# Pool-engine planing of x in the steady-state loop: semaphore thresholds before the planing copy and before the edge copies

A Trainium2 kernel in raw Bass, reviewed for correctness before it was run.

## The reference

~~~python
import numpy as np
import jax
import jax.numpy as jnp
def _softmax(x, axis=-1):
    return jax.nn.softmax(x, axis=axis)
def _gelu(x):
    return jax.nn.gelu(x, approximate=True)
def _silu(x):
    return jax.nn.silu(x)
def _sigmoid(x):
    return jax.nn.sigmoid(x)
def _layernorm(x, axis=-1, eps=1e-05):
    m = jnp.mean(x, axis=axis, keepdims=True)
    v = jnp.var(x, axis=axis, keepdims=True)
    return (x - m) / jnp.sqrt(v + eps)
def _scatter_add(tgt, idx, src, axis=0):
    return tgt.at[idx].add(src)
def _segment_sum(src, seg, n):
    return jax.ops.segment_sum(src, seg, n)
kernel_name = 'mk_cond_resid_d4_seqx_r2_5446cb'
def setup_inputs(seed: int=0):
    np.random.seed(seed)
    _w = jnp.asarray
    def _rec_inputs():
        import jax
        import jax.numpy as jnp
        _rk = jax.random.key(seed)
        x = -0.000125 + 0.9999 * jax.random.normal(jax.random.fold_in(_rk, 1), (32, 128, 2048), jnp.float32)
        _lenS = 128 - jax.random.randint(jax.random.fold_in(_rk, 7), (32,), 0, max(1, 128 // 4) + 1, jnp.int32)
        _lenS2 = 128 - jax.random.randint(jax.random.fold_in(_rk, 8), (32,), 0, max(1, 128 // 4) + 1, jnp.int32)
        cond_128 = 0.0061147 + 1.02565 * jax.random.normal(jax.random.fold_in(_rk, 11), (32, 128), jnp.float32)
        fside_S_0 = -0.022604 + 0.987366 * jax.random.normal(jax.random.fold_in(_rk, 12), (128,), jnp.float32)
        return (x, cond_128, fside_S_0)
    x, cond_128, fside_S_0 = _rec_inputs()
    def _L0_cond_setup():
        import jax, jax.numpy as jnp
        import numpy as np
        from jax import lax
        N, C_IN, L = (32, 128, 2048)
        C_OUT, K, GROUPS = (128, 9, 4)
        C_DIM, PAD, STRIDE = (128, 4, 1)
        key = jax.random.key(seed)
        k1, k2, k3, k4, k5 = jax.random.split(key, 5)
        x = jax.random.normal(k1, (N, C_IN, L), dtype=jnp.float32)
        c = jax.random.normal(k2, (N, C_DIM), dtype=jnp.float32)
        weight = jax.random.normal(k3, (C_OUT, C_IN // GROUPS, K), dtype=jnp.float32)
        c_weight = jax.random.normal(k4, (C_OUT, C_DIM), dtype=jnp.float32)
        bias = jax.random.normal(k5, (C_OUT,), dtype=jnp.float32)
        return {'x': x, 'c': c, 'weight': weight, 'c_weight': c_weight, 'bias': bias}
    _L0_cond_all = _L0_cond_setup()
    _L0_cond_in = {k: v for k, v in _L0_cond_all.items() if k in ('weight', 'c_weight')}
    del _L0_cond_all
    def _L1_cond_setup():
        import jax, jax.numpy as jnp
        import numpy as np
        K = 8
        T = 1.0
        D_EMBD = 128
        IN_C = 128
        OUT_C = 128
        BS = 32
        H = 2048
        HID = 128
        key = jax.random.key(seed)
        ks = jax.random.split(key, 10)
        s = lambda fan_in: 1.0 / np.sqrt(fan_in)
        return {'x': jax.random.normal(ks[0], (BS, IN_C, H), dtype=jnp.float32), 'embedding': jax.random.normal(ks[1], (BS, D_EMBD), dtype=jnp.float32), 'W0': jax.random.normal(ks[2], (D_EMBD, HID), dtype=jnp.float32) * s(D_EMBD), 'b0': jnp.zeros((HID,), dtype=jnp.float32), 'W1': jax.random.normal(ks[3], (HID, HID), dtype=jnp.float32) * s(HID), 'b1': jnp.zeros((HID,), dtype=jnp.float32), 'W2': jax.random.normal(ks[4], (HID, K), dtype=jnp.float32) * s(HID), 'b2': jnp.zeros((K,), dtype=jnp.float32), 'weight': jax.random.normal(ks[5], (K, OUT_C, IN_C, 1), dtype=jnp.float32) * s(IN_C), 'bias_k': jax.random.normal(ks[6], (K, OUT_C), dtype=jnp.float32) * 0.1}
    _L1_cond_all = _L1_cond_setup()
    _L1_cond_in = {k: v for k, v in _L1_cond_all.items() if k in ('W0', 'b0', 'W1', 'b1', 'W2', 'b2', 'weight', 'bias_k')}
    del _L1_cond_all
    def _L2_cond_setup():
        import jax, jax.numpy as jnp
        import numpy as np
        K = 8
        T = 1.0
        D_EMBD = 128
        IN_C = 128
        OUT_C = 128
        BS = 32
        H = 2048
        HID = 128
        key = jax.random.key(seed)
        ks = jax.random.split(key, 10)
        s = lambda fan_in: 1.0 / np.sqrt(fan_in)
        return {'x': jax.random.normal(ks[0], (BS, IN_C, H), dtype=jnp.float32), 'embedding': jax.random.normal(ks[1], (BS, D_EMBD), dtype=jnp.float32), 'W0': jax.random.normal(ks[2], (D_EMBD, HID), dtype=jnp.float32) * s(D_EMBD), 'b0': jnp.zeros((HID,), dtype=jnp.float32), 'W1': jax.random.normal(ks[3], (HID, HID), dtype=jnp.float32) * s(HID), 'b1': jnp.zeros((HID,), dtype=jnp.float32), 'W2': jax.random.normal(ks[4], (HID, K), dtype=jnp.float32) * s(HID), 'b2': jnp.zeros((K,), dtype=jnp.float32), 'weight': jax.random.normal(ks[5], (K, OUT_C, IN_C, 1), dtype=jnp.float32) * s(IN_C), 'bias_k': jax.random.normal(ks[6], (K, OUT_C), dtype=jnp.float32) * 0.1}
    _L2_cond_all = _L2_cond_setup()
    _L2_cond_in = {k: v for k, v in _L2_cond_all.items() if k in ('W0', 'b0', 'W1', 'b1', 'W2', 'b2', 'weight', 'bias_k')}
    del _L2_cond_all
    def _L3_cond_setup():
        import jax, jax.numpy as jnp
        import numpy as np
        from jax import lax
        N, C_IN, L = (32, 128, 2048)
        C_OUT, K, GROUPS = (128, 9, 4)
        C_DIM, PAD, STRIDE = (128, 4, 1)
        key = jax.random.key(seed)
        k1, k2, k3, k4, k5 = jax.random.split(key, 5)
        x = jax.random.normal(k1, (N, C_IN, L), dtype=jnp.float32)
        c = jax.random.normal(k2, (N, C_DIM), dtype=jnp.float32)
        weight = jax.random.normal(k3, (C_OUT, C_IN // GROUPS, K), dtype=jnp.float32)
        c_weight = jax.random.normal(k4, (C_OUT, C_DIM), dtype=jnp.float32)
        bias = jax.random.normal(k5, (C_OUT,), dtype=jnp.float32)
        return {'x': x, 'c': c, 'weight': weight, 'c_weight': c_weight, 'bias': bias}
    _L3_cond_all = _L3_cond_setup()
    _L3_cond_in = {k: v for k, v in _L3_cond_all.items() if k in ('weight', 'c_weight')}
    del _L3_cond_all
    return {'x': x, 'cond_128': cond_128, 'fside_S_0': fside_S_0, 'L0_cond_weight': _L0_cond_in['weight'], 'L0_cond_c_weight': _L0_cond_in['c_weight'], 'L1_cond_W0': _L1_cond_in['W0'], 'L1_cond_b0': _L1_cond_in['b0'], 'L1_cond_W1': _L1_cond_in['W1'], 'L1_cond_b1': _L1_cond_in['b1'], 'L1_cond_W2': _L1_cond_in['W2'], 'L1_cond_b2': _L1_cond_in['b2'], 'L1_cond_weight': _L1_cond_in['weight'], 'L1_cond_bias_k': _L1_cond_in['bias_k'], 'L2_cond_W0': _L2_cond_in['W0'], 'L2_cond_b0': _L2_cond_in['b0'], 'L2_cond_W1': _L2_cond_in['W1'], 'L2_cond_b1': _L2_cond_in['b1'], 'L2_cond_W2': _L2_cond_in['W2'], 'L2_cond_b2': _L2_cond_in['b2'], 'L2_cond_weight': _L2_cond_in['weight'], 'L2_cond_bias_k': _L2_cond_in['bias_k'], 'L3_cond_weight': _L3_cond_in['weight'], 'L3_cond_c_weight': _L3_cond_in['c_weight']}
def reference(x, cond_128, fside_S_0, L0_cond_weight, L0_cond_c_weight, L1_cond_W0, L1_cond_b0, L1_cond_W1, L1_cond_b1, L1_cond_W2, L1_cond_b2, L1_cond_weight, L1_cond_bias_k, L2_cond_W0, L2_cond_b0, L2_cond_W1, L2_cond_b1, L2_cond_W2, L2_cond_b2, L2_cond_weight, L2_cond_bias_k, L3_cond_weight, L3_cond_c_weight):
    import jax
    import jax.numpy as jnp
    def _L0_cond_ref(x, c, weight, c_weight, bias):
        import jax, jax.numpy as jnp
        import numpy as np
        from jax import lax
        N, C_IN, L = (32, 128, 2048)
        C_OUT, K, GROUPS = (128, 9, 4)
        C_DIM, PAD, STRIDE = (128, 4, 1)
        out = lax.conv_general_dilated(x, weight, window_strides=(STRIDE,), padding=[(PAD, PAD)], dimension_numbers=('NCH', 'OIH', 'NCH'), feature_group_count=GROUPS)
        ctx = jnp.einsum('nd,od->no', c, c_weight)
        out = out + ctx[:, :, None] + bias[None, :, None]
        return out
    def _L1_cond_ref(x, embedding, W0, b0, W1, b1, W2, b2, weight, bias_k):
        import jax, jax.numpy as jnp
        import numpy as np
        K = 8
        T = 1.0
        D_EMBD = 128
        IN_C = 128
        OUT_C = 128
        BS = 32
        H = 2048
        HID = 128
        h = jax.nn.gelu(embedding @ W0 + b0, approximate=False)
        h = jax.nn.gelu(h @ W1 + b1, approximate=False)
        att = jax.nn.softmax((h @ W2 + b2) / T, axis=-1)
        agg_w = jnp.einsum('bk,koi->boi', att, weight[..., 0])
        agg_b = att @ bias_k
        out = jnp.einsum('boi,bih->boh', agg_w, x) + agg_b[:, :, None]
        return out
    def _L2_cond_ref(x, embedding, W0, b0, W1, b1, W2, b2, weight, bias_k):
        import jax, jax.numpy as jnp
        import numpy as np
        K = 8
        T = 1.0
        D_EMBD = 128
        IN_C = 128
        OUT_C = 128
        BS = 32
        H = 2048
        HID = 128
        h = jax.nn.gelu(embedding @ W0 + b0, approximate=False)
        h = jax.nn.gelu(h @ W1 + b1, approximate=False)
        att = jax.nn.softmax((h @ W2 + b2) / T, axis=-1)
        agg_w = jnp.einsum('bk,koi->boi', att, weight[..., 0])
        agg_b = att @ bias_k
        out = jnp.einsum('boi,bih->boh', agg_w, x) + agg_b[:, :, None]
        return out
    def _L3_cond_ref(x, c, weight, c_weight, bias):
        import jax, jax.numpy as jnp
        import numpy as np
        from jax import lax
        N, C_IN, L = (32, 128, 2048)
        C_OUT, K, GROUPS = (128, 9, 4)
        C_DIM, PAD, STRIDE = (128, 4, 1)
        out = lax.conv_general_dilated(x, weight, window_strides=(STRIDE,), padding=[(PAD, PAD)], dimension_numbers=('NCH', 'OIH', 'NCH'), feature_group_count=GROUPS)
        ctx = jnp.einsum('nd,od->no', c, c_weight)
        out = out + ctx[:, :, None] + bias[None, :, None]
        return out
    x = x + _L0_cond_ref(x, cond_128, L0_cond_weight, L0_cond_c_weight, fside_S_0)
    x = x + _L1_cond_ref(x, cond_128, L1_cond_W0, L1_cond_b0, L1_cond_W1, L1_cond_b1, L1_cond_W2, L1_cond_b2, L1_cond_weight, L1_cond_bias_k)
    x = x + _L2_cond_ref(x, cond_128, L2_cond_W0, L2_cond_b0, L2_cond_W1, L2_cond_b1, L2_cond_W2, L2_cond_b2, L2_cond_weight, L2_cond_bias_k)
    x = x + _L3_cond_ref(x, cond_128, L3_cond_weight, L3_cond_c_weight, fside_S_0)
    return x
_drawn_inputs = setup_inputs
def setup_inputs(seed=0):
    import zlib
    import numpy as np
    out = dict(_drawn_inputs(seed))
    spreads = {'L1_cond_b0': (0.0, 0.699),
     'L1_cond_b1': (0.0, 0.491),
     'L1_cond_b2': (0.0, 0.386),
     'L2_cond_b0': (0.0, 0.746),
     'L2_cond_b1': (0.0, 0.38),
     'L2_cond_b2': (0.0, 0.436)}
    factors = {'L1_cond_bias_k': 38.07, 'L2_cond_bias_k': 40.526}
    for name, (base, spread) in spreads.items():
        noise = np.random.default_rng([zlib.crc32(name.encode()), seed]).standard_normal(out[name].shape)
        drawn = base * np.exp(spread * noise) if base else spread * noise
        out[name] = jnp.asarray(drawn.astype(out[name].dtype))
    for name, factor in factors.items():
        out[name] = (out[name] * factor).astype(out[name].dtype)
    return out
~~~

## The kernel before

This version deadlocked:

~~~text
DeadlockException: Deadlock detected!
simulate(): machine quiescent with 15 timeline(s) still parked — deadlock:
  core 0 I-1212: parked on SemWait { wait: SyncWait { sync_type: semaphore, id: 170, ant_name: Some("conv0_done"), wait_mode: sem_ge_imm, wait_value: Some(13), wait_reg: None }, receive_overhead_ns: 8 }
  core 0 I-1214: parked on DeviceAcquire { device: Engine { engine: Activation, component: WAIT_STAGE }, role: OTHER, parts: DeviceParts { mask: 65535, mode: 0 } }
  core 0 I-1216: parked on DeviceAcquire { device: Engine { engine: Activation, component: WAIT_STAGE }, role: OTHER, parts: DeviceParts { mask: 65535, mode: 0 } }
  core 0 I-1218: parked on DeviceAcquire { device: Engine { engine: Activation, component: WAIT_STAGE }, role: OTHER, parts: DeviceParts { mask: 65535, mode: 0 } }
  core 0 I-1220: parked on DeviceAcquire { device: Engine { engine: Activation, component: WAIT_STAGE }, role: OTHER, parts: DeviceParts { mask: 65535, mode: 0 } }
  core 0 I-2595: parked on SemWait { wait: SyncWait { sync_type: semaphore, id: 171, ant_name: Some("y_hi_done"), wait_mode: sem_ge_imm, wait_value: Some(13), wait_reg: None }, receive_overhead_ns: 7 }
  core 0 I-2597: parked on DeviceAcquire { device: Engine { engine: DVE, component: WAIT_STAGE }, role: OTHER, parts: DeviceParts { mask: 65535, mode: 0 } }
  core 0 I-2599: parked on DeviceAcquire { device: Engine { engine: DVE, component: WAIT_STAGE }, role: OTHER, parts: DeviceParts { mask: 65535, mode: 0 } }
[cut]
~~~

Parts that the change does not touch are left out, as marked.

~~~python
from contextlib import ExitStack
import concourse.bass as bass
from concourse import mybir
F32 = mybir.dt.float32
F32R = mybir.dt.float32r
ALU = mybir.AluOpType
ACT = mybir.ActivationFunctionType
AX = mybir.AxisListType
N, C, L = 32, 128, 2048
G = 4
GC = C // G
TAPS, PAD = 9, 4
PH = C // GC
S = L // PH
BLK = 64
ROWS = S // BLK
ROW = (ROWS + 2) * BLK
PLAIN = 1
SHIFTS = TAPS + PH - 1
TURNS = 3 * SHIFTS
ORDER = [*range(PH, 2 * PH), *range(PH), *range(2 * PH, SHIFTS)]
WHOLE = [*range(PH, 2 * PH), PH - 1, 2 * PH]
PARTIAL = PH - 1
FIRST_MIXED = 2
K = 8
D = 128
DMA = 16
RELAY = G * DMA
SQ = 32
RUNS = 4
FINE = 5
ATT = 2 * K
BIAS = 2 * G + 1
MIXED = K + 1
SAMPLES = N // G
PLANED = 2
def conditioned_residual_kernel(nc, x, cond, side, conv0_w, ctx0_w, mix1, mix2, conv3_w, ctx3_w, out):
    ctx = ExitStack()
    with ctx:
        def sb(name, shape, dt=F32):
            return ctx.enter_context(nc.sbuf_tensor(name, shape, dt))
        def sem(name):
            return ctx.enter_context(nc.semaphore(name))
# ... lines 44 to 107 left out
        ps = ctx.enter_context(nc.psum_tensor("ps", [C, 8, 512], F32))
# ... lines 109 to 162 left out
        x1_planed = sem("x1_planed")
        x_planed = sem("x_planed")
        x_hi_done = sem("x_hi_done")
        x_full_edged = sem("x_full_edged")
        x_hi_edged = sem("x_hi_edged")
        x_lo_edged = sem("x_lo_edged")
        x_lo_done = sem("x_lo_done")
        conv0_done = sem("conv0_done")
        y_hi_done = sem("y_hi_done")
        y_lo_done = sem("y_lo_done")
        mats_step = sem("mats_step")
        mats_hi_done = sem("mats_hi_done")
        mats_lo_done = sem("mats_lo_done")
        prod_done = sem("prod_done")
        prod_summed = sem("prod_summed")
        prod_hi_done = sem("prod_hi_done")
        prod_lo_done = sem("prod_lo_done")
        first_hi = sem("first_hi")
        first_hi_pool = sem("first_hi_pool")
        first_lo = sem("first_lo")
        first_lo_pool = sem("first_lo_pool")
        mix_w_spread = [sem(f"mix_w_spread{i}") for i in range(2)]
        mix_done = sem("mix_done")
        z_hi_done = sem("z_hi_done")
        z_lo_done = sem("z_lo_done")
        z_edged = sem("z_edged")
        plain_ends = sem("plain_ends")
        far_zeroed = sem("far_zeroed")
        conv3_done = sem("conv3_done")
        out_act = sem("out_act")
        out_dve = sem("out_dve")
        out_relaid = sem("out_relaid")
        out_woven = sem("out_woven")
        halves_woven = sem("halves_woven")
        last_conv_done = [sem(f"last_conv_done{h}") for h in range(2)]
        last_evac = [sem(f"last_evac{h}") for h in range(2)]
        last_turned = [sem(f"last_turned{h}") for h in range(2)]
        last_runs = [sem(f"last_runs{h}") for h in range(2)]
        last_biased = [sem(f"last_biased{h}") for h in range(2)]
        woven_stored = sem("woven_stored")
        out_stored = [sem(f"out_stored{i}") for i in range(2)]
        block = ctx.enter_context(nc.Block())
        def wait(eng, s, value):
            if not isinstance(value, int) or value > 0:
                eng.wait_ge(s, value)
        class Step:
            def __init__(self, half, parity):
                self.half, self.parity, self.i = half, parity, 2 * half + parity
            def has(self, d):
                return not isinstance(self.half, int) or 0 <= self.i + d < N
            def at(self, i):
                return isinstance(self.half, int) and self.i == i
            def par(self, d):
                return (self.parity + d) % 2
            def pair(self, d):
                return self.half + (self.parity + d) // 2
        LOOP = (2, (N - 4) // 2)
        ALL = [Step(i // 2, i % 2) for i in range(N + 1)]
        def bank(t, d):
            return G * t.par(d)
        def fine(t, d):
            return t.has(d) and not (isinstance(t.half, int) and t.i + d < FINE)
        def prod_at(t, d):
            if t.at(-d):
                return ps[:, 6:7, 384:512]
            if t.at(1 - d):
                return ps[:, 0:1, 0:C]
            return ps[:, bank(t, d - 1):bank(t, d - 1) + G, 0:2 * C if fine(t, d) else C]
        def planes(buf, s):
            return buf[:, PH * s.start:PH * s.stop].rearrange("c (s p) -> c p s", p=PH)
        def half(h):
            return slice(h * S // 2, (h + 1) * S // 2)
        def rows_half(buf, h):
            return buf.rearrange("c p (a b) -> c p a b", a=ROWS)[:, :, :, h * BLK // 2:(h + 1) * BLK // 2]
        def x_half(buf, h):
            return buf[:, h * L // 2:(h + 1) * L // 2].rearrange("c (b a p) -> c p a b", p=PH, a=ROWS)
        def plain(t, d):
            return isinstance(t.half, int) and (t.i + d < PLAIN or t.i + d == N - 1)
        def home(t, d):
            return slice(1, S + 1) if plain(t, d) else slice(BLK, BLK + S)
        def edges(buf, above=slice(0, PH), below=slice(0, PH)):
            v = buf[:, :, :].rearrange("c p (a b) -> c p a b", b=BLK)
            return ((v[:, above, 0, 1:BLK], v[:, above, ROWS, 0:BLK - 1]),
                    (v[:, below, ROWS + 1, 0:BLK - 1], v[:, below, 1, 1:BLK]))
        def mixed(t, d):
            return not isinstance(t.half, int) or t.i + d >= FIRST_MIXED
        def split_edges(t, d, buf):
            return edges(buf, slice(PH - 1, PH), slice(0, 1)) if mixed(t, d) else edges(buf)
        def full_edges(buf):
            return edges(buf, slice(0, PARTIAL), slice(1, PH))
        def x_order(t, d, buf):
            return buf.rearrange("c (s p) -> c p s", p=PH) if plain(t, d) else \
                buf.rearrange("c (b a p) -> c p a b", p=PH, a=ROWS)
        def row_order(t, d, buf):
            return buf if plain(t, d) else buf.rearrange("c p (a b) -> c p a b", a=ROWS)
        z_last = (x_hi[0], x_lo[0])
        def z_home(t, d):
            return z_last if t.at(N - 1 - d) else (z_hi, z_lo)
        HALF = S // 2
        last_taps = x_in[0][:, 0:4 * HALF].rearrange("c (h g s) -> c h g s", h=2, g=2)
        last_mid = x_in[1][:, :].rearrange("c (h g s) -> c h g s", h=2, g=G)
        last_out = x_full[0][:, :, :].rearrange("c p s -> c (p s)")[:, 0:L].rearrange("c (h g s) -> c h g s", h=2, g=G)
        def blocks(mid):
            return mid.rearrange("c (p o b) -> c b o p", p=PH, o=SQ // PH)
        def columns_of(mid):
            return mid.rearrange("c (p r j) -> c j p r", p=PH, r=SQ)
        def positions(run):
            return run.rearrange("c (j s p) -> c j p s", s=SQ, p=PH)
        def last_bank(h):
            return G * (1 - h)
        def phase_columns(w, l, p):
            view = w[l][:, p:p + TAPS, :]
            return view[:, :, GC * p:GC * p + GC] if l == 0 else view[:, :, p:C:PH]
        def rows(r):
            return slice(GC * r, GC * r + GC)
        def first_part(p, h):
            return mix_w[0][rows(p), :, h, :].bitcast(F32), prod[:, h, :].bitcast(F32)
        def spreads(t, d):
            return RELAY * (t.pair(d) + t.par(d))
        @block.sync
        def _(sp):
            def load_x(t, d):
                b = t.i + d
                if isinstance(b, int) and b - 2 < PLANED:
                    wait(sp, x_lo_done, b - 1)
                else:
                    sp.wait_ge(x_planed, b - 1 - PLANED)
                sp.dma_start(x_in[t.par(d)][:, :], x[b]).then_inc(x_loaded[t.par(d)], DMA)
            def relay_out(t, d, phases=range(PH)):
                b = t.i + d
                sp.wait_ge(out_act, 2 * (b + 1))
                sp.wait_ge(out_dve, 2 * (b + 1))
                wait(sp, out_woven, b)
                for p in phases:
                    sp.dma_start(out_planes[:, p, :], out_taps[p:C:PH, :, :]).then_inc(out_relaid, DMA)
            def store(t, d):
                b = t.i + d
                sp.wait_ge(out_woven, b + 1)
                sp.dma_start(out[b].rearrange("(g o) x -> o g x", g=G), out_sb[t.par(d)][:, :]).then_inc(out_stored[t.par(d)], DMA)
            def spread_first():
                sp.wait_ge(prod_hi_done, 1)
                for p in range(2):
                    sp.dma_start(*first_part(p, 0)).then_inc(first_hi, DMA)
                sp.wait_ge(prod_lo_done, 1)
                for p in range(2):
                    sp.dma_start(*first_part(p, 1)).then_inc(first_lo, DMA)
            def spread_mix_w(t, d):
                b = t.i + d
                sp.wait_ge(prod_hi_done, b + 1)
                sp.wait_ge(prod_lo_done, b + 1)
                wait(sp, mix_done, PH * (b - 1))
                for p in range(PH):
                    sp.dma_start(mix_w[t.par(d)][rows(p), :, :, :].rearrange("o g h z -> o g (h z)").bitcast(F32),
                                 prod[:, :, :].rearrange("m h z -> m (h z)").bitcast(F32))\
                      .then_inc(mix_w_spread[t.par(d)], DMA)
            def one(t):
                if t.has(-2):
                    relay_out(t, -2)
                if t.has(3):
                    load_x(t, 3)
                if t.at(2):
                    spread_mix_w(t, 0)
                if t.has(-2):
                    store(t, -2)
                if t.has(1) and not t.at(1):
                    spread_mix_w(t, 1)
            for h in range(2):
                sp.dma_start(x_in[0][:, h * L // 2:(h + 1) * L // 2], x[0, :, h * L // 2:(h + 1) * L // 2])\
                  .then_inc(x0_halves[h], DMA)
            for l, m in enumerate((mix1, mix2)):
                sp.dma_start(mlp_w[l][0], m[0]).then_inc(hidden_w_in[0], DMA)
            sp.dma_start(mlp_rows[4:5, :], side.rearrange("(a c) -> a c", a=1)).then_inc(mlp_rows_in, DMA)
            for l, m in enumerate((mix1, mix2)):
                sp.dma_start(mlp_w[l][1], m[2]).then_inc(hidden_w_in[1], DMA)
            for l, w in enumerate((ctx0_w, ctx3_w)):
                sp.dma_start(ctx_in[l], w).then_inc(ctx_w_in[l], DMA)
            sp.dma_start(conv_in[1], conv3_w).then_inc(conv_w_in[1], DMA)
            sp.dma_start(mix2_in, mix2[6].rearrange("k o i -> o k i")).then_inc(mix2_arrived, DMA)
            sp.dma_start(mix1_w[:, :, :], mix1[6].rearrange("k o i -> o k i")).then_inc(mix1_arrived, DMA)
            sp.dma_start(x_in[1][:, :], x[1]).then_inc(x_loaded[1], DMA)
            zero = Step(0, 0)
            spread_first()
            load_x(zero, 2)
            load_x(zero, 3)
            spread_mix_w(zero, 1)
            for t in ALL[1:N]:
                one(t)
            relay_out(ALL[N], -2, range(2))
            def store_group(h, g):
                if g >= 2:
                    sp.wait_ge(last_runs[h], g + 1)
                else:
                    sp.wait_ge(last_biased[h], g + 1)
                sp.dma_start(out[N - 1, rows(g), h * L // 2:(h + 1) * L // 2].rearrange("o (i x) -> o i x", i=RUNS),
                             last_out[:, h, g, :]).then_inc(out_stored[1], DMA)
            store_group(0, 2)
            store_group(0, 3)
            store_group(0, 0)
            store_group(0, 1)
            for g in range(G - 1):
                store_group(1, g)
            sp.wait_ge(out_stored[0], DMA * (N // 2 - 1))
            sp.wait_ge(woven_stored, 2 * DMA)
            sp.wait_ge(out_stored[1], DMA * (N // 2 - 1 + 2 * G))
        @block.gpsimd
        def _(pool):
            def plane_x(t, d):
                b = t.i + d
                pool.wait_ge(x_loaded[t.par(d)], DMA * (t.pair(d) + t.par(d)))
                pool.wait_ge(x_lo_done, b)
                pool.wait_ge(x_hi_done, b)
                pool.wait_ge(conv0_done, G * b)
                x = x_full[t.par(d)]
                pool.tensor_copy(row_order(t, d, x[:, :, home(t, d)]), x_order(t, d, x_in[t.par(d)][:, :])).then_inc(x_planed, 1)
                if not plain(t, d):
                    pool.wait_ge(x_planed, b + d + 1 - PLANED)
                    for o, i in full_edges(x):
                        last = pool.tensor_copy(o, i)
                    last.then_inc(x_full_edged, 1)
            def weave_out(t, d):
                b = t.i + d
                pool.wait_ge(out_relaid, RELAY * (b + 1))
                if b + 3 < N:
                    if fine(t, 1):
                        pool.wait_ge(mats_lo_done, 2 * (b + 3 - FINE + 1))
                    else:
                        pool.wait_ge(mats_step, 2 * K * (b + 4))
                wait(pool, out_stored[t.par(d)], DMA * t.pair(d))
                pool.tensor_copy(x_order(t, d, out_sb[t.par(d)][:, :]), row_order(t, d, out_planes[:, :, :]))\
                    .then_inc(out_woven, 1)
            def first_planes(t, d):
                pool.wait_ge(x_loaded[t.par(d)], DMA * (t.pair(d) + t.par(d)))
                pool.wait_ge(x_hi_done, 2)
                pool.wait_ge(x_lo_done, 2)
                for h in range(2):
                    if h == 0:
                        pool.wait_ge(z_hi_done, 1)
                    else:
                        pool.wait_ge(y_hi_done, G + 1)
                        pool.wait_ge(prod_lo_done, 2)
                    last = pool.tensor_copy(rows_half(x_full[t.par(d)][:, :, home(t, d)], h), x_half(x_in[t.par(d)], h))
                last.then_inc(x_planed, 1)
                pool.wait_ge(x_planed, 1)
                for o, i in full_edges(x_full[t.par(d)]):
                    last = pool.tensor_copy(o, i)
                last.then_inc(x_full_edged, 1)
            def one(t):
                if t.has(1):
                    plane_x(t, 1)
                if t.has(-2):
                    weave_out(t, -2)
            pool.memset(y_hi[:, 0, :].bitcast(F32), 0.0).then_inc(zeros_done, 1)
            pool.memset(ident[:, :], 0.0).then_inc(ident_step, 1)
            pool.wait_ge(ident_step, 1)
            pool.affine_select(out=ident[:, :], in_=ident[:, :], compare_op=ALU.not_equal, fill=1.0, base=0,
                               pattern=[[-1, C]], channel_multiplier=1).then_inc(ident_step, 1)
            pool.memset(ones[:, :], 1.0).then_inc(ident_step, 1)
            for w in (taps_hi[0], taps_lo[0]):
                pool.memset(w[:, 0:PH - 1, :].bitcast(F32), 0.0).then_inc(taps_zeroed[0], 1)
                pool.memset(w[:, TAPS:SHIFTS, :].bitcast(F32), 0.0).then_inc(taps_zeroed[0], 1)
            for buf in x_hi + x_lo + [z_hi, z_lo]:
                pool.memset(buf[:, :, 0:S + 2:S + 1].bitcast(F32), 0.0).then_inc(halo_done, 1)
            pool.memset(key_pair[:, K:2 * K], 0.0).then_inc(key_zeroed, 1)
            pool.memset(att_block, 0.0).then_inc(att_padded, 1)
            for n, m in enumerate((mix1, mix2)):
                pool.dma_start(key_w[n], m[4]).then_inc(key_w_in, DMA)
                pool.dma_start(key_b[:, K * n:K * n + K], m[5].rearrange("(a k) -> a k", a=1)).then_inc(key_b_in, DMA)
            for l, m in enumerate((mix1, mix2)):
                pool.dma_start(bias_k[K * l:K * l + K, :], m[7]).then_inc(bias_k_in, DMA)
            def spread_first():
                pool.wait_ge(prod_hi_done, 1)
                pool.dma_start(*first_part(PH - 1, 0)).then_inc(first_hi_pool, DMA)
                pool.wait_ge(prod_lo_done, 1)
                for p in range(2, PH):
                    pool.dma_start(*first_part(p, 1)).then_inc(first_lo_pool, DMA)
            def end_rows(i):
                pool.wait_ge(conv0_done, G * (i + 1))
                for buf in (x_hi[i % 2], x_lo[i % 2]):
                    pool.memset(buf[:, :, S + 1:S + 2].bitcast(F32), 0.0).then_inc(plain_ends, 1)
                if i == N - 3:
                    pool.memset(x_full[i % 2][:, :, S + 1:S + 2], 0.0).then_inc(plain_ends, 1)
            def store_woven(h):
                pool.wait_ge(halves_woven, h + 1)
                pool.dma_start(out[N - 2, :, h * L // 2:(h + 1) * L // 2].rearrange("(g o) x -> o g x", g=G),
                               out_sb[0][:, h * L // 2:(h + 1) * L // 2]).then_inc(woven_stored, DMA)
            for buf in x_hi + x_lo + [z_hi, z_lo]:
                pool.memset(buf[:, :, ROW - 1:ROW].bitcast(F32), 0.0).then_inc(far_zeroed, 1)
            for buf in x_full:
                pool.memset(buf[:, :, 0:ROW:ROW - 1], 0.0).then_inc(far_zeroed, 1)
            spread_first()
            first_planes(ALL[1], 1)
            for t in ALL[2:N]:
                if t.i >= N - 2:
                    end_rows(t.i - 1)
                one(t)
            store_woven(0)
            store_woven(1)
        HALOS = 6
        FAR = 8
        @block.scalar
        def _(act):
            def high_x(t, d):
                b, p = t.i + d, t.par(d)
                act.wait_ge(x_planed, b + 1 - PLANED)
                act.wait_ge(conv0_done, G * (b - 1))
                act.activation(x_hi[p][:, :, home(t, d)], x_full[p][:, :, home(t, d)], ACT.Copy).then_inc(x_hi_done, 1)
                if not plain(t, d):
                    act.wait_ge(x_hi_done, b + 1)
                    for o, i in split_edges(t, d, x_hi[p]):
                        last = act.activation(o, i.bitcast(F32), ACT.Copy)
                    last.then_inc(x_hi_edged, 1)
            def edges_low_x(t, d):
                b, p = t.i + d, t.par(d)
                act.wait_ge(x_lo_done, b + 1)
                for o, i in split_edges(t, d, x_lo[p]):
                    last = act.activation(o, i.bitcast(F32), ACT.Copy)
                last.then_inc(x_lo_edged, 1)
            def edges_z(t):
                for z, done in ((z_hi, z_hi_done), (z_lo, z_lo_done)):
                    act.wait_ge(done, 2 * (t.i + 1))
                    for o, i in edges(z):
                        last = act.activation(o, i.bitcast(F32), ACT.Copy)
                last.then_inc(z_edged, 1)
            def plane_x1(h):
                act.wait_ge(x_loaded[1], DMA)
                act.activation(rows_half(x_full[1][:, :, BLK:BLK + S], h), x_half(x_in[1], h), ACT.Copy).then_inc(x1_planed, 1)
            def high_x1():
                act.wait_ge(x1_planed, 2)
                act.activation(x_hi[1][:, :, BLK:BLK + S], x_full[1][:, :, BLK:BLK + S], ACT.Copy).then_inc(x_hi_done, 1)
                act.wait_ge(x_hi_done, 2)
                for o, i in edges(x_hi[1]):
                    last = act.activation(o, i.bitcast(F32), ACT.Copy)
                last.then_inc(x_hi_edged, 1)
            def high_y(t):
                b = t.i
                for g in range(G):
                    act.wait_ge(conv0_done, G * b + g + 1)
                    act.activation(y_hi[:, g, :], ps[:, bank(t, 0) + g, :], ACT.Identity,
                                   bias=bias_tab[:, b, g:g + 1]).then_inc(y_hi_done, 1)
            def high_z(t):
                b = t.i
                if t.at(0):
                    act.wait_ge(bias_tab_done, 3)
                for h in range(2):
                    act.wait_ge(mix_done, PH * b + 2 * h + 2)
                    k = bank(t, 0) + 2 * h
                    act.activation(z_home(t, 0)[0][:, 2 * h:2 * h + 2, home(t, 0)], ps[:, k:k + 2, :], ACT.Identity,
                                   bias=bias_tab[:, b, 2 * G:BIAS]).then_inc(z_hi_done, 1)
            def evac_out(t, d):
                b = t.i + d
                wait(act, out_relaid, RELAY * b)
                for g in range(2):
                    act.wait_ge(conv3_done, G * b + g + 1)
                    act.activation(out_taps[:, g, :], ps[:, bank(t, d) + g, :], ACT.Identity,
                                   bias=bias_tab[:, b, G + g:G + g + 1]).then_inc(out_act, 1)
            def taps_high(l, p):
                act.wait_ge(taps_zeroed[l], 4)
                act.wait_ge(taps_raw_step[l], 2)
                act.activation(phase_columns(taps_hi, l, p), taps_raw[l][:, :, :], ACT.Copy)\
                   .then_inc(taps_hi_done[l], 1)
            def spread_first():
                act.wait_ge(prod_hi_done, 1)
                act.dma_start(*first_part(2, 0)).then_inc(first_hi, DMA)
            def gelus(m):
                act.wait_ge(hidden_psum, m + 1)
                act.wait_ge(mlp_cols_done, 1)
                for l in range(2):
                    o, h = hid[l][m], ps[:, 6, 64 + 32 * (2 * m + l):96 + 32 * (2 * m + l)]
                    if m == 1:
                        o = o.rearrange("c (a n) -> c a n", a=G)
                        h = h.rearrange("c (a n) -> c a n", a=1).to_broadcast([C, G, N])
                    act.activation(o, h, ACT.Gelu, bias=mlp_b[l][m]).then_inc(hidden_done, 1)
            def mix2_transposed(h):
                act.wait_ge(mix2T_psum, h + 1)
                act.activation(mix2_wT[:, 4 * h:4 * h + 4, :].rearrange("i k o -> i (k o)"), ps[:, 4 + h, :],
                               ACT.Copy).then_inc(mix2T_done, 1)
            def high_mats(t, d):
                b = t.i + d
                act.wait_ge(prod_done, G * b)
                for n, (hi, mat) in enumerate(((mat1_hi[:, :], mat1), (mat2T_parts[:, 0, :], mat2T))):
                    act.wait_ge(mats_step, 2 * K * b + 2 * (K - 1) + n + 1)
                    act.activation(hi, mat[:, :], ACT.Copy).then_inc(mats_hi_done, 1)
            def one(t):
                if fine(t, 1):
                    high_mats(t, 1)
                if t.has(0):
                    high_y(t)
                if t.has(1):
                    high_x(t, 1)
                if t.at(N - 1):
                    high_z(t)
                    evac_out(t, -1)
                else:
                    evac_out(t, -1)
                    if t.at(1):
                        high_z(t)
                    if not plain(t, 1):
                        edges_low_x(t, 1)
                    if not t.at(1):
                        high_z(t)
                    if not plain(t, 0):
                        edges_z(t)
            def relay_last():
                act.wait_ge(out_act, 2 * (N - 1))
                act.wait_ge(out_dve, 2 * (N - 1))
                act.wait_ge(out_woven, N - 2)
                for p in range(2, PH):
                    act.dma_start(out_planes[:, p, :], out_taps[p:C:PH, :, :]).then_inc(out_relaid, DMA)
            def evac_last(h):
                for g in range(2, G):
                    act.wait_ge(last_conv_done[h], g + 1)
                    act.activation(last_taps[:, h, g - 2, :], ps[:, last_bank(h) + g, 0:HALF], ACT.Identity,
                                   bias=bias_tab[:, N - 1, G + g:G + g + 1]).then_inc(last_evac[h], 1)
            def bias_last():
                for g in range(2):
                    act.wait_ge(last_runs[1], g + 1)
# ... lines 579 to 880 left out
        def _(pe):
# ... lines 882 to 908 left out
            def conv0_mixed(t, middle=None):
# ... lines 910 to 922 left out
                if not plain(t, 0):
                    pe.wait_ge(x_full_edged, b + 1 - PLANED)
                pe.wait_ge(x_lo_done, b + 1)
                whole_turns(bank(t, 0), 0, hi, lo, [(2, d) for d in near], step, False)
# ... lines 927 to 929 left out
                if middle:
                    middle()
                partial_turns(bank(t, 0), 0, full, conv0_done, step)
            def conv0(t, turns=range(TURNS)):
                b = t.i
# ... lines 935 to 938 left out
                for low in (False, True):
# ... lines 940 to 944 left out
                    x = (x_hi[t.par(0)], x_lo[t.par(0)])
                    conv_turns(bank(t, 0), 0, *x, conv0_done, inside, 1 if plain(t, 0) else BLK)
                    if across:
                        if t.at(PLAIN):
                            pe.wait_ge(far_zeroed, FAR)
                        pe.wait_ge(x_lo_edged if low else x_hi_edged, b + 1 - PLAIN)
                        conv_turns(bank(t, 0), 0, *x, conv0_done, across, BLK)
            def conv3(t, d, turns=range(TURNS)):
                b = t.i + d
# ... lines 954 to 1026 left out
            MID = TURNS // 2
            LATER = 20
# ... lines 1029 to 1164 left out
_INS = ['x', 'cond_128', 'fside_S_0', 'L0_cond_weight', 'L0_cond_c_weight',
# ... lines 1166 to 1168 left out
def kernel(**inputs):
# ... lines 1170 to 1175 left out
    for name in _INS:
# ... lines 1177 to 1180 left out
        a[name] = nc.dram_tensor(f"in_{name}", v.shape, _mybir.dt.from_np(v.dtype), kind="ExternalInput").ap()
    out = nc.dram_tensor("out", (N, C, L), F32, kind="ExternalOutput").ap()
# ... lines 1183 to 1188 left out
~~~

## The change

From sample 2 on, the Pool engine rearranges each sample of x from `x_in` into phase planes in the double-buffered `x_full`, then, except for the plain sample 31, copies the wrapped edge rows that the partial turns of the first convolution read. The change restates two thresholds in `plane_x` in terms of the sample being planed, `b = t.i + d`. The planing copy now waits for the convolution that last read the same `x_full` buffer, sample `b - 2`. The edge copies wait for the planing copy of sample `b` itself.

~~~diff
--- before.py
+++ after.py
@@ -370,13 +370,13 @@
                 b = t.i + d
                 pool.wait_ge(x_loaded[t.par(d)], DMA * (t.pair(d) + t.par(d)))
                 pool.wait_ge(x_lo_done, b)
                 pool.wait_ge(x_hi_done, b)
-                pool.wait_ge(conv0_done, G * b)
+                pool.wait_ge(conv0_done, G * (b - 1))
                 x = x_full[t.par(d)]
                 pool.tensor_copy(row_order(t, d, x[:, :, home(t, d)]), x_order(t, d, x_in[t.par(d)][:, :])).then_inc(x_planed, 1)
                 if not plain(t, d):
-                    pool.wait_ge(x_planed, b + d + 1 - PLANED)
+                    pool.wait_ge(x_planed, b + 1 - PLANED)
                     for o, i in full_edges(x):
                         last = pool.tensor_copy(o, i)
                     last.then_inc(x_full_edged, 1)
             def weave_out(t, d):
~~~

## The check

The check is the build for the chip, then a run in the instruction-level simulator with its race detector on. The run must end, and the outputs must be finite and agree with the reference within bounds. The ways it can end:

A. it passes
B. a data race: two accesses to the same memory (SBUF, PSUM or DRAM) that nothing orders, a PSUM bank conflict among them
C. a semaphore race: a wait that different increments can meet, or an increment or clear that is not ordered with a wait and can change what the wait sees
D. deadlock or hang: instructions wait on each other for ever, whether the build finds the cycle, the simulator stops, or the run times out
E. NaN or inf turns up in an output or on the way
F. wrong values: finite, but they differ from the reference by more than the check allows
G. a read of memory that was never written or still holds another tile's data, or an access out of bounds
H. the build refuses the kernel: no space, an operand or instruction that the hardware rules do not allow, or a check of the builder such as low-precision accumulation
I. the chip stops the program with an error

## The review, before the run

**The old stall.** `x_planed` counts from sample 2, because `PLANED = 2`. After sample `b` is planed it holds `b - 1`. The old wait with `d = 1` asked for `b`. At `b = 3` Pool needed 3 and had produced 2, and only Pool increments this semaphore.

`x_full_edged` therefore stayed at 1, while `conv0_mixed` for sample 3 needs `b + 1 - PLANED` = 2. That matches ACT parked on `conv0_done >= 13` and DVE on `y_hi_done >= 13`. ACT had already passed `high_x` for sample 3, so `x_planed` had reached 2. The new wait asks for 2, and the self-wait is gone.

**`x_full` reuse, the riskiest part.** The looser wait is `conv0_done >= G * (b - 1)`, meaning samples 0 to `b - 2` are finished. There are two buffers chosen by parity, so planing `b` overwrites sample `b - 2`. Its readers are:
- PE partial turns of conv0 `b - 2`, covered exactly. At `b = 3` the value is 8, and at `b = 31` it is 120.
- ACT `high_x` and the DVE low split, covered by `x_hi_done >= b` and `x_lo_done >= b`, one sample more than needed.
- Pool's edge copies of `b - 2`. PE waits for `x_full_edged` before the partial turns of that convolution, so `conv0_done` implies them.

`high_y` takes y from PSUM plus a bias, so the residual does not appear to read `x_full` later. The hidden DVE code cannot be checked for this.

**Edge rows.** `full_edges` writes planes 0–2 of row 0 and planes 1–3 of row 9. Shifts 0–2 and 9–11 read these, and the remaining shifts are in `WHOLE`. The old readers are covered by the same conv0 wait. The new source data is covered by the corrected `x_planed` wait. The corner columns 0 and 639 are zeroed under `far_zeroed`, whose eight increments match `FAR = 8`.

**`x_full_edged` counts.** Samples 2 to 30 give 29 increments. The last wait, at `b = 30`, asks for 29. Sample 31 is plain, makes no edge copies and skips that wait.

**`x_in` reuse.** `load_x` for `b >= 4` waits for `x_planed >= b - 3`, which is sample `b - 2` planed. `x_loaded` expects 32 at `b = 3` on parity 1 (samples 1 and 3), which agrees.

**Further cycles.**
- Pool step `t` planes `t + 1`, then weaves `t - 2`. The planing waits only on work for sample `t` or earlier, plus its load.
- Sync issues `relay_out(t, -2)` before `load_x(t, 3)` and before `store`, so the weave can obtain its relay.
- The weave also waits on the matrices of `t + 1`. These depend on prod of sample `t`, not on the later spread of `t + 1`.
- At `t = 2` the threshold is `mats_step >= 64`, four samples at 16 each. At `t = 30` it is `mats_lo_done >= 54`, 27 fine samples at two each. Neither exceeds production.

**The tail.** `end_rows(29)` waits for 120 and zeroes column 513 of `x_full[1]` before sample 31 is planed into columns 1–512. `end_rows(30)` needs 124, which does not require conv0 of sample 31. `x_full[0]` as `last_out` is written only once groups of the last convolution's first half are done, well after conv0 of sample 30.

**Semaphore discipline, shapes and numerics.** `x_planed` and `x_full_edged` have one incrementing engine, and `conv0_done` is raised by PE. Shapes, dtypes and access patterns are unchanged. The earlier run already executed the sample 3 planing copy and sample 2 edges without a reported fault.

**Least trusted.** The new `conv0_done` threshold, because it allows planing while conv0 `b - 1` still runs. That convolution reads the other parity, so the overlap looks safe. Next is the steady state after sample 3, which the previous run never reached and whose DVE and PE code is partly hidden.

Chances: A 76%, B 6%, C 2%, D 8%, E 1%, F 4%, G 1%, H 1%, I 1%.

Forecast: A.

## The result

The version passed the check. It also gave the right result on a Trainium2 chip.

## Why

**Edge wait.** `x_planed` counts from sample 2: `first_planes` raises it to 1, and each `plane_x` adds 1. After sample `b` it holds `b - 1`, and `pool.wait_ge(x_planed, b + 1 - PLANED)` asks for exactly that.

The old line, `b + d + 1 - PLANED` with `d = 1`, asked for `b`. At Pool's first steady trip, `t.i = 2` and `b = 3`, it needed 3 where 2 existed. The shown code's next increment is the copy in the following trip's `plane_x`, which comes after the wait in Pool's own stream. Pool waited on itself.

The printed stall fits. ACT's `high_y` for sample 3 asks for `G * 3 + 1 = 13` on `conv0_done`. PE's sample 3 asks for `x_full_edged` at 2, while only `first_planes` had raised it. ACT could reach that point only after `high_x` of sample 3, which needs `x_planed >= 2`, so Pool's copy was done and its edge copies were not. Pool's own parked entry is not in the printed part of the list. Its place follows from the arithmetic.

A slip the other way, to `b - PLANED`, would let the wait pass on the previous sample's count. No semaphore would then make the edge copies wait for the planing copy they read (not run).

**Reuse of `x_full`.** Planing `b` overwrites the buffer of sample `b - 2`. `pool.wait_ge(conv0_done, G * (b - 1))` means that samples 0 to `b - 2` are finished. The mixed convolution raises `conv0_done` in its final step, `partial_turns(bank(t, 0), 0, full, conv0_done, step)`, which is the step handed `full`.

Convolution `b - 1` may still be running, but `x = x_full[t.par(d)]` selects the opposite parity. ACT guards its matching `x_hi` buffer with the same threshold in `high_x`.

ACT's reads of sample `b - 2` are covered by `pool.wait_ge(x_hi_done, b)`, and the low split by `x_lo_done`, each with one sample to spare.

One sample looser, `G * (b - 2)`, would cover only convolutions up to `b - 3` by itself, and safety would rest on another wait. In ACT's `one(t)`, `high_y(t)` comes before `high_x(t, 1)`, so `x_hi_done >= b` implies that `high_y` of `b - 2` has passed its last wait, `conv0_done >= G * (b - 1)`. By the printed order the buffer would still be covered, but through ACT's order rather than by Pool's own `conv0_done` wait (not run).

**Counts to the end.** Samples 2 to 30 make 29 increments of `x_full_edged`, and the last wait asks for `30 + 1 - 2 = 29`. Sample 31 is plain and skips both the edge copies and that wait.

**Tail.** `end_rows(29)` waits for 120 and precedes the planing of sample 31 in Pool's order. `end_rows(30)` needs 124, four for each of samples 0 to 30, so it does not wait for the last convolution.

**What the evidence does not settle.** Both lines changed together. The old `G * b` wait was met at `b = 3`, since Pool made that copy, so it did not cause the printed stall. Whether the kernel would pass with only the edge wait corrected was not run. The exact instructions carrying the PE increments and the DVE reads lie in omitted lines. For those, the passing run with the race detector is the support.

## On a chip

A simulator pass does not by itself show that consecutive Pool instructions are safe on silicon: the Trainium skill's GPSIMD page says program order does not hold the eight cores together, and a read of partitions another core wrote needs a semaphore wait. Here the edge copies keep the partition dimension and also wait on `x_planed`, so by the code that hazard is closed. The right result on a Trainium2 chip agrees, though it does not test every interleaving.

## The review in hindsight

The forecast was right. The deciding step was counting `x_planed` from its start, "it holds `b - 1`", and seeing that "only Pool increments this semaphore". That identified the old stall as a self-wait and showed the new threshold to be exact. Checking the looser `conv0_done` wait against buffer parity and against each reader of sample `b - 2` closed the main race suspicion.

One supporting point bears on shapes and access patterns but not on the new overlap: "The earlier run already executed the sample 3 planing copy and sample 2 edges without a reported fault." That copy ran under the stricter `G * b` wait, and the sample 2 edges came from `first_planes`. Neither exercised the new overlap with convolution `b - 1`; the parity argument carries that. The review also did not state that the old `conv0_done` wait was already met at the stall, which separates the deadlock fix from the relaxation.

## What to carry to other kernels

When a semaphore counts from a later sample than zero, write its value after each trip and compare every wait with it. A wait on a semaphore that only the waiting engine raises must never ask for more than the increments that engine has issued earlier in its stream. When a reuse wait on a double buffer is loosened, list all readers of the sample two back and check that some wait covers each. Also compute what one sample looser would admit, and follow the neighbouring waits through the other engines' instruction order to see whether they make up the difference.
